# A change to a kernel

A Trainium2 kernel in raw Bass. Each change is traced through the code before it is run; then its result is given, and at the end why.

## The inputs

From the reference program:

~~~python
kernel_name = 'mk_prb_d1_jaxref_r8_0dc7c0'
_drawn_inputs = setup_inputs
def setup_inputs(seed: int=0):
    np.random.seed(seed)
    _w = jnp.asarray
    def _L0_attn_setup():
        import jax, jax.numpy as jnp
        import numpy as np
        HEADS = 16
        DIM_HEAD = 64
        RMS_EPS = 1e-12
        key = jax.random.key(seed)
        k1, k2, k3 = jax.random.split(key, 3)
        b, n, dim = (2, 256, 128)
        dim_inner = HEADS * DIM_HEAD
        x = jax.random.normal(k1, (b, n, dim), dtype=jnp.float32)
        gamma = jnp.ones((dim,), dtype=jnp.float32)
        w_qkv = jax.random.normal(k2, (dim, 3 * dim_inner), dtype=jnp.float32) * dim ** (-0.5)
        w_out = jax.random.normal(k3, (dim_inner, dim), dtype=jnp.float32) * dim_inner ** (-0.5)
        return {'x': x, 'gamma': gamma, 'w_qkv': w_qkv, 'w_out': w_out}
    _L0_attn_in = _L0_attn_setup()
    def _L0_ffn_setup():
        import jax, jax.numpy as jnp
        import numpy as np
        B, S, D, F, E = (2, 256, 128, 512, 8)
        LN_EPS = 1e-05
        def _layer_norm(x, gamma, beta):
            mu = jnp.mean(x, axis=-1, keepdims=True)
            var = jnp.mean(jnp.square(x - mu), axis=-1, keepdims=True)
            return (x - mu) * jax.lax.rsqrt(var + LN_EPS) * gamma + beta
        key = jax.random.key(seed)
        ks = jax.random.split(key, 8)
        def xavier(k, shape):
            fan_in, fan_out = (shape[-1], shape[-2])
            a = jnp.sqrt(6.0 / (fan_in + fan_out))
            return jax.random.uniform(k, shape, jnp.float32, -a, a)
        return {'tgt': jax.random.normal(ks[0], (B, S, D), jnp.float32), 'Wr': xavier(ks[1], (E, D)), 'br': jnp.zeros((E,), jnp.float32), 'W1': xavier(ks[2], (E, F, D)), 'b1': jnp.zeros((E, F), jnp.float32), 'W2': xavier(ks[3], (E, D, F)), 'b2': jnp.zeros((E, D), jnp.float32), 'gamma': jnp.ones((D,), jnp.float32), 'beta': jnp.zeros((D,), jnp.float32)}
    _L0_ffn_in = _L0_ffn_setup()
    _d = {'L0_attn_x': _L0_attn_in['x'], 'L0_attn_gamma': _L0_attn_in['gamma'], 'L0_attn_w_qkv': _L0_attn_in['w_qkv'], 'L0_attn_w_out': _L0_attn_in['w_out'], 'L0_ffn_Wr': _L0_ffn_in['Wr'], 'L0_ffn_br': _L0_ffn_in['br'], 'L0_ffn_W1': _L0_ffn_in['W1'], 'L0_ffn_b1': _L0_ffn_in['b1'], 'L0_ffn_W2': _L0_ffn_in['W2'], 'L0_ffn_b2': _L0_ffn_in['b2'], 'L0_ffn_gamma': _L0_ffn_in['gamma'], 'L0_ffn_beta': _L0_ffn_in['beta']}
    _x0 = _d['L0_attn_x']
    _d['L0_attn_x'] = jax.random.normal(jax.random.fold_in(jax.random.key(seed), 1), (4, 1024, 128), dtype=_x0.dtype)
    del _x0
    return _d
def setup_inputs(seed=0):
    import zlib
    import numpy as np
    out = dict(_drawn_inputs(seed))
    spreads = {'L0_attn_gamma': (1.0, 0.2),
     'L0_ffn_br': (0.0, 0.1),
     'L0_ffn_b1': (0.0, 0.1),
     'L0_ffn_b2': (0.0, 0.1),
     'L0_ffn_gamma': (1.0, 0.2),
     'L0_ffn_beta': (0.0, 0.1)}
    factors = {}
    for name, (base, spread) in spreads.items():
        noise = np.random.default_rng([zlib.crc32(name.encode()), seed]).standard_normal(out[name].shape)
        drawn = base * np.exp(spread * noise) if base else spread * noise
        out[name] = jnp.asarray(drawn.astype(out[name].dtype))
    for name, factor in factors.items():
        out[name] = (out[name] * factor).astype(out[name].dtype)
    return out
~~~

## The kernel

This version passes the check below. Parts that the changes do not touch are left out, as marked.

~~~python
from contextlib import ExitStack
import concourse.bass as bass
from concourse import mybir
ALU = mybir.AluOpType
ACT = mybir.ActivationFunctionType
AX_X = mybir.AxisListType.X
AX_XY = mybir.AxisListType.XY
F32 = mybir.dt.float32
F32R = mybir.dt.float32r
BF16 = mybir.dt.bfloat16
I32 = mybir.dt.int32
U32 = mybir.dt.uint32
P = 128
BANK = 512
# ... lines 15 to 19 left out
def attention_and_experts(nc, x, attn_gamma, w_qkv, w_out, w_router, b_router,
                          w1, b1, w2, b2, ffn_gamma, ffn_beta, out):
    BATCH, SEQ, D = x.shape
    EXPERTS, FF, _ = w1.shape
    HEAD = 64
    HEADS = w_out.shape[0] // HEAD
    PAIRS = HEADS // 2
    TILES = SEQ // P
    ALL_TILES = BATCH * TILES
    GROUP = BANK // P
    FT = FF // P
    SCALE = float(HEAD) ** -0.5
# ... lines 32 to 34 left out
    with ExitStack() as whole:
        def sb(ctx, name, shape, dt=F32):
            return ctx.enter_context(nc.sbuf_tensor(name, shape, dt))
        def ps(ctx, name, shape, dt=F32):
            return ctx.enter_context(nc.psum_tensor(name, shape, dt))
        def sem(name):
            return whole.enter_context(nc.semaphore(name))
        acc = sb(whole, "acc", [P, ALL_TILES, D])
        nT = sb(whole, "nT", [P, ALL_TILES * P])
        nT_hi = sb(whole, "nT_hi", [P, ALL_TILES * P], F32R)
        nT_lo = sb(whole, "nT_lo", [P, ALL_TILES * P], F32R)
        ident = sb(whole, "ident", [P, P])
# ... lines 47 to 50 left out
        wqk_hi = sb(whole, "wqk_hi", [P, 2, P], F32R)
        wqk_lo = sb(whole, "wqk_lo", [P, 2, P], F32R)
# ... lines 53 to 55 left out
        weights = sb(whole, "weights", [P, 2, ALL_TILES])
        CUT = [0, 12, ALL_TILES]
        REGIONS = len(CUT) - 1
        RT = [CUT[r + 1] - CUT[r] for r in range(REGIONS)]
        MOST = max(RT)
        REGION = [2 * n + EXPERTS - 1 for n in RT]
        FIRST_TILE = [sum(REGION[:r]) for r in range(REGIONS + 1)]
        SORTED = FIRST_TILE[REGIONS]
        ZERO_TILES = 6
        ZERO_CUT = [0, -(-REGION[0] // ZERO_TILES), SORTED // ZERO_TILES]
        assert SORTED % ZERO_TILES == 0
        sorted_x = nc.dram_tensor("sorted_x", [SORTED * P, D], F32).ap()
        sorted_y = nc.dram_tensor("sorted_y", [SORTED * P, D], F32).ap()
        x_loaded = [sem(f"x_loaded{i}") for i in range(BATCH)]
        w1_loaded = [sem(f"w1_loaded{i}") for i in range(2)]
        w2_loaded = sem("w2_loaded")
# ... lines 72 to 77 stand in the diff
        scale_ready = sem("scale_ready")
        nrm_ready = sem("nrm_ready")
        turned = sem("turned")
        act_read = sem("act_read")
        bank_free = [sem(f"bank_free{i}") for i in range(4)]
# ... lines 83 to 85 left out
        chosen_ready = sem("chosen_ready")
        counted = sem("counted")
        slots_ready = sem("slots_ready")
        scattered = [sem(f"scattered{i}") for i in range(REGIONS)]
        rows_loaded = [sem(f"rows_loaded{i}") for i in range(2)]
        rows_turned = sem("rows_turned")
        rows_hi = sem("rows_hi")
        rows_split = sem("rows_split")
# ... lines 94 to 103 left out
        def rsqrt_step(dve, n, v, y, t):
            if n == 0:
                return dve.tensor_scalar(t.bitcast(I32), v.bitcast(I32), 1, None, ALU.logical_shift_right)
            if n == 1:
                return dve.tensor_scalar(y.bitcast(I32), t.bitcast(I32), -1.0, float(0x5F3759DF), ALU.mult, ALU.add)
            if (n - 2) % 3 == 0:
                return dve.tensor_tensor(t, y, y, ALU.mult)
            if (n - 2) % 3 == 1:
                return dve.scalar_tensor_tensor(out=t, in0=t, scalar=-0.5, in1=v, op0=ALU.mult, op1=ALU.mult)
            return dve.scalar_tensor_tensor(out=y, in0=t, scalar=1.5, in1=y, op0=ALU.add, op1=ALU.mult)
# ... lines 114 to 117 left out
        def w_hi(act, hp):
            act.wait_ge(qkv_loaded, hp * 16 + 16)
            act.activation(wqk_hi[:], w_raw[:, 0:2], ACT.Copy).then_inc(wqk_hi_done, 1)
        def w_lo(dve, hp):
            dve.wait_ge(wqk_hi_done, hp + 1)
            dve.tensor_tensor(wqk_lo[:], w_raw[:, 0:2], wqk_hi[:].bitcast(F32),
                              ALU.subtract).then_inc(wqk_split, 1)
        with ExitStack() as ph1:
# ... lines 126 to 129 left out
            xn = sb(ph1, "xn", [P, ALL_TILES, D])
            nrm = sb(ph1, "nrm", [P, 2, TILES, D])
# ... lines 132 to 143 left out
            agamma = sb(ph1, "agamma", [P, 1])
            ones = sb(ph1, "ones", [P, P])
            earlier = sb(ph1, "earlier", [P, P])
            before = sb(ph1, "before", [P, EXPERTS, EXPERTS])
# ... lines 148 to 151 left out
            stats = sb(ph1, "stats", [P, MOST, 6])
            moments = sb(ph1, "moments", [P, MOST, 2])
            var2 = sb(ph1, "var2", [P, 2, MOST])
            root = sb(ph1, "root", [P, 2, MOST])
            tmp = sb(ph1, "tmp", [P, 2, MOST])
            nscale = sb(ph1, "nscale", [P, ALL_TILES])
            xnT = sb(ph1, "xnT", [P, 2, BANK])
            first_wins = sb(ph1, "first_wins", [P, EXPERTS])
            logit = [sb(ph1, f"logit{n}", [P, MOST, EXPERTS]) for n in range(2)]
            best = sb(ph1, "best", [P, 2, MOST])
            tied = sb(ph1, "tied", [P, MOST, EXPERTS])
            winner = sb(ph1, "winner", [P, MOST])
            chosen = sb(ph1, "chosen", [P, MOST, EXPERTS])
            pick = [sb(ph1, f"pick{r}", [P, 2, RT[r], EXPERTS]) for r in range(REGIONS)]
            prod = [sb(ph1, f"prod{r}", [P, 2, RT[r], EXPERTS]) for r in range(REGIONS)]
            two_f = [sb(ph1, f"two_f{r}", [P, 2, RT[r]]) for r in range(REGIONS)]
            gap = [sb(ph1, f"gap{r}", [P, RT[r]]) for r in range(REGIONS)]
            second = [sb(ph1, f"second{r}", [P, RT[r]]) for r in range(REGIONS)]
            upto = [sb(ph1, f"upto{r}", [P, EXPERTS, RT[r]]) for r in range(REGIONS)]
            totals = [sb(ph1, f"totals{r}", [P, EXPERTS, RT[r]]) for r in range(REGIONS)]
# ... lines 172 to 176 left out
            slot = sb(ph1, "slot", [P, MOST, EXPERTS])
            past = sb(ph1, "past", [P, max(REGION), EXPERTS])
            expert_f = sb(ph1, "expert_f", [P, max(REGION)])
            tile_expert = sb(ph1, "tile_expert", [P, SORTED], I32)
            rowsT_hi = sb(ph1, "rowsT_hi", [P, 2, P], F32R)
            rowsT_lo = sb(ph1, "rowsT_lo", [P, 2, P], F32R)
            rows = w2_raw[:, 0:2].rearrange("p a b -> p (a b)")[:, 0:2 * LOAD * D].rearrange(
                "p (i q d) -> p i q d", i=2, q=LOAD)
            hidden = w1_raw[:, 0:2 * FT].rearrange("p (i f) d -> p i (f d)", i=2)
            hiddenT = w1_raw[:, 2 * FT:4 * FT].rearrange("p (i f) d -> p i f d", i=2)
# ... lines 187 to 211 stand in the diff
            def has(j, i, tile):
                return i is not None or 0 <= j + tile < SORTED
            def expert_of(eng, tile):
                return eng.value_load(tile_expert[0:1, bass.ds(tile, 1)], min_val=0, max_val=EXPERTS - 1)
            def times(k, i, ring):
                return k // ring
            with nc.Block() as block:
                @block.sync
                def _(sp):
                    for b in range(BATCH):
                        sp.dma_start(acc[:, b * TILES:(b + 1) * TILES],
                                     x_tiles[:, b * TILES:(b + 1) * TILES]).then_inc(x_loaded[b], 16)
                    qkv_weights(sp, 0)
                    sp.wait_ge(set_up, 1)
# ... lines 226 to 231 left out
                    sp.wait_ge(turned, at_unit[("w2", 1)] + 1)
                    for m, (a, b, r) in enumerate(LOADS):
                        if a == FIRST_TILE[r]:
                            sp.wait_ge(scattered[r], 16 * 2 * RT[r])
# ... lines 236 to 239 left out
                def _(pool):
                    pool.memset(zeros[:], 0.0).then_inc(set_up, 1)
                    pool.memset(ident[:], 1.0)
# ... lines 243 to 248 left out
                    pool.memset(before[:], 1.0).then_inc(set_up, 1)
                    pool.wait_ge(set_up, 2)
# ... lines 251 to 253 left out
                    pool.affine_select(out=ident[:], in_=ident[:], pattern=[[1, P]], compare_op=ALU.is_equal,
                                       fill=0.0, base=0, channel_multiplier=-1).then_inc(set_up, 1)
                    pool.affine_select(out=earlier[:], in_=earlier[:], pattern=[[1, P]], compare_op=ALU.is_gt,
                                       fill=0.0, base=0, channel_multiplier=-1).then_inc(set_up, 1)
                    pool.affine_select(out=before[:], in_=before[:], pattern=[[1, EXPERTS], [-1, EXPERTS]],
                                       compare_op=ALU.is_gt, fill=0.0, base=0,
                                       channel_multiplier=0).then_inc(set_up, 1)
                    pool.tensor_copy(tile_no[:], tile_no_int[:]).then_inc(set_up, 1)
                    for r in range(REGIONS):
                        for i in range(r + 1):
                            pool.wait_ge(zeroed[i], 16 * (ZERO_CUT[i + 1] - ZERO_CUT[i]))
                        pool.wait_ge(slots_ready, r + 1)
                        for t in range(CUT[r], CUT[r + 1]):
                            for n in range(2):
                                pool.indirect_dma_start(
# ... lines 269 to 277 stand in the diff
                    w1_src = w1.rearrange("e (f p) d -> p (e f) d", p=P)
                    with nc.allow_non_contiguous_dma(reason="one column of gamma"):
                        act.dma_start(agamma[:], attn_gamma.rearrange("(p a) -> p a", a=1)).then_inc(small_loaded, 16)
                    act.dma_start(wr_raw[:], w_router).then_inc(small_loaded, 16)
# ... lines 282 to 285 left out
                        act.dma_start(w1_raw[:, i * half:(i + 1) * half],
                                      w1_src[:, i * half:(i + 1) * half]).then_inc(w1_loaded[i], 16)
                    act.dma_start(w2_raw[:], w2.rearrange("e d f -> d e f")).then_inc(w2_loaded, 16)
                    act.dma_start(b2_all[:], b2.partition_broadcast(P)).then_inc(b2_loaded, 16)
# ... lines 290 to 297 stand in the diff
                        ins.then_inc(nrm_ready, 1)
                    def evacuate(u):
                        kind, n = units[u]
                        src = bank[u % 4]
                        act.wait_ge(turned, u + 1)
                        cols = slice(n * BANK, (n + 1) * BANK)
                        if kind == "w1":
                            act.activation(w1T_hi[:, n], src[:], ACT.Copy).then_inc(act_read, 1)
                        elif kind == "n":
                            act.activation(nT[:, cols], src[:], ACT.Copy, scale=agamma[:, 0:1])
                            act.activation(nT_hi[:, cols], src[:], ACT.Copy,
                                           scale=agamma[:, 0:1]).then_inc(bank_free[u % 4], 1)
                        elif kind == "wr":
                            act.activation(wrT[:], src[:, 0:EXPERTS], ACT.Copy).then_inc(bank_free[u % 4], 1)
                        elif kind == "xn":
                            if n >= 2:
                                act.wait_ge(logits_done, n - 1)
                            act.activation(xnT[:, n % 2], src[:], ACT.Copy).then_inc(bank_free[u % 4], 1)
                        elif kind == "w2":
                            act.activation(w2T[:, n].rearrange("p f d -> p (f d)"), src[:],
                                           ACT.Copy).then_inc(bank_free[u % 4], 1)
                        elif kind == "b1":
                            act.activation(b1T[:], src[:, 0:EXPERTS * FT], ACT.Copy).then_inc(bank_free[u % 4], 1)
# ... lines 321 to 324 left out
                    for u in range(len(units)):
                        if units[u] == ("w1", 0):
                            normed(0)
                        if units[u] == ("w2", 0):
# ... lines 329 to 341 stand in the diff
                        if has(j, i, 1):
                            rows_to_hi(j + 1, k + 1)
                        if has(j, i, -1):
# ... lines 345 to 348 left out
                                                     bias=b1T[:, bass.ds(e * FT + f, 1)])
                            ins.then_inc(relu_done, 1)
                        if has(j, i, -3):
# ... lines 352 to 361 stand in the diff
                @block.vector
                def _(dve):
                    steps = [0]
                    def then(ins):
                        steps[0] += 1
                        ins.then_inc(dve_step, 1)
                        dve.wait_ge(dve_step, steps[0])
                    dve.sem_inc(rows_turned, LOAD + 1)
                    dve.sem_inc(expert_copied, 4)
                    for n in range(RESULTS):
                        dve.sem_inc(expert_stored[n], 16)
                    def statistics(r):
                        for t in range(RT[r]):
                            if t == 0 or (CUT[r] + t) % TILES == 0:
                                dve.wait_ge(x_loaded[(CUT[r] + t) // TILES], 16)
                            ins = dve.bn_stats(stats[:, t], acc[:, CUT[r] + t])
                        then(ins)
                        for t in range(RT[r]):
                            ins = dve.bn_aggr(moments[:, t], stats[:, t])
                        then(ins)
                    def layernorm(r):
                        n = RT[r]
                        tiles = slice(CUT[r], CUT[r + 1])
                        var, y, t = var2[:, :, 0:n], root[:, :, 0:n], tmp[:, :, 0:n]
                        dve.tensor_scalar(mean[:, tiles], moments[:, 0:n, 0], 1.0, None, ALU.mult)
                        dve.tensor_scalar(var[:, 0], moments[:, 0:n, 1], LN_EPS, None, ALU.add)
                        then(dve.tensor_scalar(var[:, 1], moments[:, 0:n, 1], float(D), TINY, ALU.mult, ALU.max))
                        for step in range(RSQRT_STEPS):
                            then(rsqrt_step(dve, step, var, y, t))
                        then(dve.tensor_scalar(rstd[:, tiles], y[:, 0], 1.0, None, ALU.mult))
                        for g in range(CUT[r] // GROUP, CUT[r + 1] // GROUP):
                            for i in range(g * GROUP, (g + 1) * GROUP):
                                ins = dve.tensor_scalar(xn[:, i], acc[:, i], mean[:, i:i + 1], rstd[:, i:i + 1],
                                                        ALU.subtract, ALU.mult)
                            ins.then_inc(xn_ready, 1)
                        then(dve.tensor_tensor(t[:, 0], y[:, 1], var[:, 1], ALU.mult))
                        then(dve.tensor_tensor(t[:, 0], t[:, 0], y[:, 0], ALU.mult))
                        then(dve.tensor_scalar(t[:, 0], t[:, 0], RMS_EPS, None, ALU.max))
                        then(dve.reciprocal(t[:, 1], t[:, 0]))
                        dve.tensor_scalar(nscale[:, tiles], t[:, 1], float(D) ** 0.5, None,
                                          ALU.mult).then_inc(scale_ready, 1)
                    def lower(e):
                        u = at_unit[("w1", e)]
                        dve.wait_ge(act_read, w1_units.index(u) + 1)
                        dve.tensor_tensor(w1T_lo[:, e], bank[u % 4][:], w1T_hi[:, e].bitcast(F32),
                                          ALU.subtract).then_inc(bank_free[u % 4], 1)
                    def router(r):
# ... lines 409 to 412 left out
                        dve.wait_ge(logits_done, CUT[r + 1] // GROUP)
                        then(dve.tensor_tensor(bias, lbank[:, 0:n], br_all[:].unsqueeze(1).broadcast_to(over),
                                               ALU.add))
                        for place, values in ((0, bias), (1, rest)):
                            top, mine = best[:, place, 0:n], pick[r][:, place]
                            then(dve.tensor_reduce(top, values, AX_X, ALU.max))
                            then(dve.tensor_tensor(ties, values, top.unsqueeze(2).broadcast_to(over), ALU.is_equal))
                            then(dve.tensor_tensor(ties, ties, first_wins[:].unsqueeze(1).broadcast_to(over),
                                                   ALU.mult))
                            then(dve.tensor_reduce(won, ties, AX_X, ALU.max))
                            then(dve.tensor_tensor(mine, ties, won.unsqueeze(2).broadcast_to(over), ALU.is_equal))
                            if place == 0:
                                then(dve.scalar_tensor_tensor(out=rest, in0=mine, scalar=LOWEST, in1=bias,
                                                              op0=ALU.mult, op1=ALU.add))
                        dve.tensor_tensor(chosen[:, 0:n], pick[r][:, 0], pick[r][:, 1],
                                          ALU.add).then_inc(chosen_ready, 1)
                        dve.tensor_tensor(gap[r][:], best[:, 1, 0:n], best[:, 0, 0:n],
                                          ALU.subtract).then_inc(exp_asked, 1)
                    def places(r):
                        n = RT[r]
                        toks = slice(CUT[r], CUT[r + 1])
                        put, at = upto[r], slot[:, 0:n]
                        dve.wait_ge(counted, r + 1)
                        dve.tensor_copy(totals[r][:], tbank_counts(1, r).rearrange("p t e -> p e t"))
                        then(dve.tensor_copy(at, tbank_counts(0, r)))
                        then(dve.tensor_tensor_scan(put[:].rearrange("p e t -> p (e t)"),
                                                    restart[r][:].rearrange("p e t -> p (e t)"),
                                                    totals[r][:].rearrange("p e t -> p (e t)"),
                                                    0.0, ALU.mult, ALU.add))
                        then(dve.tensor_scalar(tiles_int[:], put[:, :, n - 1], 1.0 / P,
                                               (P - 1) / P - 0.5 + 0.5 / P, ALU.mult, ALU.add))
                        then(dve.tensor_copy(tiles_of[:], tiles_int[:]))
                        then(dve.tensor_tensor(small[:], before[:], tiles_of[:].unsqueeze(1).broadcast_to(
                            [P, EXPERTS, EXPERTS]), ALU.mult))
                        then(dve.tensor_reduce(base[:], small[:], AX_X, ALU.add))
                        then(dve.tensor_tensor(ends[r][:], base[:], tiles_of[:], ALU.add))
                        then(dve.tensor_scalar(base[:], base[:], float(P), float(FIRST_TILE[r] * P), ALU.mult, ALU.add))
                        then(dve.tensor_tensor(put[:], put[:], totals[r][:], ALU.subtract))
                        then(dve.tensor_tensor(put[:], put[:], base[:].unsqueeze(2).broadcast_to(
                            [P, EXPERTS, n]), ALU.add))
                        then(dve.tensor_tensor(at, at, put[:].rearrange("p e t -> p t e"), ALU.add))
                        then(dve.tensor_tensor(prod[r][:], pick[r][:], at.unsqueeze(1).broadcast_to(
# ... lines 455 to 470 stand in the diff
                        then(dve.tensor_tensor(weights[:, 1, toks], second[r][:], weights[:, 0, toks], ALU.mult))
                    statistics(0)
                    layernorm(0)
                    statistics(1)
                    dve.wait_ge(small_loaded, 16 * 4)
                    dve.wait_ge(set_up, 6)
                    router(0)
                    places(0)
# ... lines 479 to 499 stand in the diff
                        if has(j, i, 1):
                            rows_to_lo(j + 1, k + 1)
                        if has(j, i, 0):
                            dve.wait_ge(hidden_done, j + 1)
                            dve.tensor_copy(hidden[:, k % 2], bank[k % 2][:]).then_inc(hidden_copied, 1)
                        if has(j, i, -2):
                            dve.wait_ge(expert_stored[(k - 2) % RESULTS], times(k - 2, i, RESULTS) * 16 + 16)
                            dve.wait_ge(expert_out, j - 1)
# ... lines 508 to 513 stand in the diff
                    def turn(u):
                        kind, n = units[u]
                        if u >= 4:
                            pe.wait_ge(bank_free[u % 4], freed(u - 4))
                        dst = bank[u % 4]
                        if kind == "w1":
                            if n % (EXPERTS // 2) == 0:
                                pe.wait_ge(w1_loaded[n // (EXPERTS // 2)], 16)
                            for f in range(FT):
                                ins = pe.transpose(dst[:, f * P:(f + 1) * P], w1_raw[:, n * FT + f], ident[:])
                        elif kind == "w2":
                            if n == 0:
                                pe.wait_ge(w2_loaded, 16)
                            for f in range(FT):
                                ins = pe.transpose(dst[:, f * P:(f + 1) * P], w2_raw[:, n, f * P:(f + 1) * P],
                                                   ident[:])
                        elif kind == "wr":
                            ins = pe.transpose(dst[:, 0:EXPERTS], wr_raw[:], ident[0:EXPERTS, 0:EXPERTS])
                        elif kind == "b1":
                            ins = pe.transpose(dst[:, 0:EXPERTS * FT], b1_raw[:],
                                               ident[0:EXPERTS * FT, 0:EXPERTS * FT])
                        else:
                            b = n // per_batch
                            if kind == "xn":
# ... lines 538 to 540 left out
                            for q in range(GROUP):
                                t = n * GROUP + q
                                src = xn[:, t] if kind == "xn" else nrm[:, b % 2, t % TILES]
                                ins = pe.transpose(dst[:, q * P:(q + 1) * P], src, ident[:])
                        ins.then_inc(turned, 1)
                    def logits(g):
                        u = at_unit[("xn", g)]
                        r = 1 if g >= GROUPS0 else 0
                        pe.wait_ge(bank_free[u % 4], freed(u))
                        if g == GROUPS0:
                            pe.wait_ge(chosen_ready, 1)
                        for q in range(GROUP):
                            ins = pe.matmul(lbank[:, g * GROUP + q - CUT[r]], xnT[:, g % 2, q * P:(q + 1) * P], wrT[:],
                                            start=True, stop=True)
                        ins.then_inc(logits_done, 1)
                    def count(r):
                        pe.wait_ge(chosen_ready, r + 1)
                        pe.matmul(tbank_counts(0, r), earlier[:], chosen[:, 0:RT[r]], start=True, stop=True)
                        pe.matmul(tbank_counts(1, r), ones[:], chosen[:, 0:RT[r]], start=True, stop=True).then_inc(counted, 1)
                    pe.wait_ge(small_loaded, 16 * 4)
                    pe.wait_ge(set_up, 5)
# ... lines 562 to 568 stand in the diff
                        if kind == "xn" and n not in (0, GROUPS0):
                            logits(n - 1)
                        if kind == "xn" and n in (GROUPS0 - 1, ALL_GROUPS - 1):
                            logits(n)
# ... lines 573 to 578 stand in the diff
                        m, n = load_of[j]
                        if n == 0:
                            pe.wait_ge(rows_loaded[m % 2], m // 2 * 16 + 16)
# ... lines 582 to 587 stand in the diff
                            e_out = tile_experts[j - 2]
                        if k == 0 and i is None:
                            turn_rows(0, 0, None)
                        if has(j, i, 1):
                            turn_rows(j + 1, k + 1, i)
                        if has(j, i, -1):
                            pe.wait_ge(hidden_copied, j)
                            for f in range(FT):
                                ins = pe.transpose(bank[2 + (k - 1) % 2][:, f * P:(f + 1) * P],
                                                   hidden[:, (k - 1) % 2, f * P:(f + 1) * P], ident[:])
                            ins.then_inc(hidden_turned, 1)
                        if has(j, i, 0):
                            pe.wait_ge(rows_split, j + 1)
                            w_hi = w1T_hi[:, bass.ds(e_in, 1)].rearrange("p e f -> p (e f)")
                            w_lo = w1T_lo[:, bass.ds(e_in, 1)].rearrange("p e f -> p (e f)")
                            pe.matmul(bank[k % 2][:], rowsT_hi[:, k % 2], w_hi, start=True, stop=False)
                            pe.matmul(bank[k % 2][:], rowsT_hi[:, k % 2], w_lo, start=False, stop=False)
                            pe.matmul(bank[k % 2][:], rowsT_lo[:, k % 2], w_hi, start=False,
                                      stop=True).then_inc(hidden_done, 1)
                        if has(j, i, -2):
                            pe.wait_ge(relu_done, j - 1)
                            pe.wait_ge(expert_copied, j - 3 + 4)
                            for f in range(FT):
                                ins = pe.matmul(obank[k % 2][:], hiddenT[:, (k - 2) % 2, f],
# ... lines 612 to 617 stand in the diff
        attn_consts = sem("attn_consts")
        max_scores = sem("max_scores")
        max_taken = sem("max_taken")
        misc_ready = sem("misc_ready")
# ... lines 622 to 645 left out
        with ExitStack() as ph2:
# ... lines 647 to 650 left out
            v_hi = [sb(ph2, f"v_hi{i}", [P, TILES, 2, HEAD + 1], F32R) for i in range(2)]
            v_lo = [sb(ph2, f"v_lo{i}", [P, TILES, 2, HEAD], F32R) for i in range(2)]
            RING = 6
            PROBS = 4
            probs = sb(ph2, "probs", [P, PROBS, BANK])
# ... lines 656 to 662 left out
            scale = sb(ph2, "scale", [HEAD, 2, BANK])
# ... lines 664 to 671 left out
            places = sb(ph2, "places", [P, 2 * GROUP], U32)
# ... lines 673 to 778 left out
            with nc.Block() as block:
                @block.sync
                def _(sp):
# ... lines 782 to 833 left out
                    for p in range(BATCH):
                        sp.wait_ge(y_added, n_y((PAIRS - 1) * BATCH + p, 1) + 3)
                        sp.dma_start(out_tiles[:, p * TILES:(p + 1) * TILES],
                                     acc[:, p * TILES:(p + 1) * TILES]).then_inc(stored, 16)
                    sp.wait_ge(stored, 16 * BATCH)
                @block.gpsimd
                def _(pool):
# ... lines 841 to 850 left out
                    pool.tensor_copy(ident16[:], ident[:]).then_inc(attn_consts, 1)
# ... lines 852 to 854 left out
                    for kind, g, c, _ in order:
                        if kind == "gather" and g:
# ... lines 857 to 860 left out
                            pool.sem_inc(waited, 1)
                            pool.indirect_dma_start(
                                two_y[:, n], None, sorted_y,
                                bass.IndirectOffsetOnAxis(ap=places[:, n:n + 1], axis=0)).then_inc(gathered, 16)
# ... lines 865 to 872 left out
                def _(act):
                    act.sem_inc(probs_ready, 2)
                    def project(p, n, u):
# ... lines 876 to 878 left out
                        if n < 4:
                            dst, cols = (q_a, k_a)[n // 2][i], slice(n % 2 * BANK, (n % 2 + 1) * BANK)
                            for s in range(2):
                                act.activation(dst[s][0:HEAD, cols], src[s * HEAD:(s + 1) * HEAD, :],
                                               ACT.Copy).then_inc(hi_done, 1)
                        else:
                            t = (n - 4) * GROUP
                            act.activation(v_hi[i][:, t:t + GROUP, :, 0:HEAD],
                                           src[:].rearrange("p (t s c) -> p t s c", s=2, c=HEAD),
                                           ACT.Copy).then_inc(v_hi_done, 1)
                    def shifts(g, half, u):
                        act.wait_ge(misc_ready, u + 1)
                        act.activation(shift[:, half], misc_ps[u % 2][0:GROUP, 0:P], ACT.Copy,
                                       scale=-1.0).then_inc(shift_turned, 1)
                    for kind, g, c, u in order:
                        if kind == "score":
# ... lines 895 to 899 left out
                            for p, ring in ((probs, PROBS), (p_hi, RING)):
                                ins = act.activation(p[:, n_chunk(g, c) % ring, 0:width],
                                                     score_ps[n_chunk(g, c) % 2][:, 0:width], ACT.Exp,
                                                     scale=SCALE)
# ... lines 904 to 910 left out
                        elif kind == "pv_low" and c in LAST:
# ... lines 912 to 916 left out
                            act.activation(raw[:, g % 2, half], head_ps[0:HEAD + 1, cols],
                                           ACT.Copy).then_inc(raw_out, 1)
                @block.vector
                def _(dve):
                    def project(p, n, u):
# ... lines 922 to 932 left out
                        for s in range(2):
# ... lines 934 to 936 left out
                            ins = dve.tensor_tensor(lo, src[s * HEAD:(s + 1) * HEAD, :], hi, ALU.subtract)
# ... lines 938 to 947 left out
                    def combine(hp, part):
# ... lines 949 to 957 left out
                        elif step in ("first", "second"):
# ... lines 959 to 961 left out
                            ins = dve.scalar_tensor_tensor(out=one, in0=two_y[:, n * GROUP + q],
# ... lines 963 to 976 left out
                        elif step == "gamma":
                            ins = dve.tensor_tensor(x_row[:], x_row[:], fgamma[:].unsqueeze(1).broadcast_to(
                                [P, GROUP, D]), ALU.mult)
                        elif step == "beta":
                            ins = dve.tensor_tensor(x_row[:], x_row[:], fbeta[:].unsqueeze(1).broadcast_to(
                                [P, GROUP, D]), ALU.add)
                        else:
                            toks = slice(hp * GROUP, (hp + 1) * GROUP)
                            ins = dve.tensor_tensor(acc[:, toks], acc[:, toks], x_row[:], ALU.add)
# ... lines 986 to 990 left out
                    def normalise(g, half):
# ... lines 992 to 994 left out
                        dve.tensor_tensor(heads[s * HEAD:(s + 1) * HEAD, cols], raw[0:HEAD, s, half], scale[:, half],
                                          ALU.mult).then_inc(normalised, 1)
                    def add_y(p, n, u):
                        tile0 = p % BATCH * TILES + n * GROUP
                        toks = slice(tile0, tile0 + GROUP)
# ... lines 1000 to 1002 left out
                        dve.tensor_tensor(acc[:, toks], misc_ps[u % 2][:].rearrange("p (t d) -> p t d", t=GROUP),
                                          acc[:, toks], ALU.add).then_inc(y_added, 1)
                    dve.sem_inc(pv_done, RING)
                    dve.sem_inc(y_added, 2)
# ... lines 1007 to 1025 left out
                def _(pe):
# ... lines 1027 to 1039 left out
                    def project(p, n, u):
                        toks = (p % BATCH) * SEQ
# ... lines 1042 to 1078 left out
                    def shifts(g, half, u):
                        dst = misc_bank(u)
                        pe.wait_ge(max_taken, n_max(g, HALF_MAX[half]) + 1)
                        pe.transpose(dst[0:GROUP, 0:P], row_max[:, g % 2, half * GROUP:(half + 1) * GROUP],
                                     ident[:]).then_inc(misc_ready, 1)
# ... lines 1084 to 1148 left out
def kernel(**inputs):
# ... lines 1150 to 1155 left out
    for name in _INS:
        a = _np.ascontiguousarray(inputs[name])
        arrays[f"in_{name}_dram"] = a
        args.append(nc.dram_tensor(f"in_{name}_dram", a.shape, _mybir.dt.from_np(a.dtype), kind="ExternalInput").ap())
    for i, (shape, dtype) in enumerate(_OUTS):
        dt = _mybir.dt.from_np(_np.dtype(dtype))
        args.append(nc.dram_tensor(f"out_{i}_dram", shape, dt, kind="ExternalOutput").ap())
# ... lines 1163 to 1166 left out
~~~

## The check

Each version is built for the chip and then run in the instruction-level simulator with its race detector on. The run must end, and the outputs must be finite and agree with the reference within bounds. A version can fail by a data race, a semaphore race, a deadlock, NaN or inf, wrong values, a read of memory that it has not written, or a refusal by the build. The simulator fills memory that was never written with NaN and refuses most reads of bytes that still belong to an earlier tile.

## Change 1, to the kernel above

~~~diff
--- before.py
+++ after.py
@@ -72,6 +72,10 @@
         small_loaded = sem("small_loaded")
         b2_loaded = sem("b2_loaded")
         set_up = sem("set_up")
+        experts_known = sem("experts_known")
+        spare_turned = sem("spare_turned")
+        spare_copied = sem("spare_copied")
+        nrm_scaled = sem("nrm_scaled")
         zeroed = [sem(f"zeroed{i}") for i in range(REGIONS)]
         dve_step = sem("dve_step")
         xn_ready = sem("xn_ready")
@@ -187,25 +191,40 @@
             result = sb(ph1, "result", [P, RESULTS, D])
             bank = [ps(ph1, f"bank{i}", [P, BANK]) for i in range(4)]
             obank = [ps(ph1, f"obank{i}", [P, D]) for i in range(2)]
-            lbank = ps(ph1, "lbank", [P, MOST, EXPERTS])
             tbank = ps(ph1, "tbank", [P, BANK])
-            turned_rows = [tbank[:, 0:P], lbank[:].rearrange("p t e -> p (t e)")[:, 0:P]]
-            assert 2 * MOST * EXPERTS <= BANK
+            spare = ps(ph1, "spare", [P, BANK])
+            lbank = tbank[:, 0:MOST * EXPERTS].rearrange("p (t e) -> p t e", e=EXPERTS)
+            turned_rows = [tbank[:, 0:P], tbank[:, P:2 * P]]
+            assert 3 * MOST * EXPERTS <= BANK
             per_batch = TILES // GROUP
             GROUPS0 = RT[0] // GROUP
+            EARLY = 4
             ALL_GROUPS = ALL_TILES // GROUP
             units = ([("wr", 0), ("b1", 0)] + [("xn", g) for g in range(GROUPS0)]
                      + [("w1", e) for e in range(4)] + [("w2", e) for e in range(4)]
                      + [("xn", g) for g in range(GROUPS0, ALL_GROUPS)] + [("w2", e) for e in range(4, EXPERTS)]
-                     + [("n", g) for g in range(4)] + [("w1", e) for e in range(4, EXPERTS)]
-                     + [("n", g) for g in range(4, ALL_GROUPS)])
+                     + [("w1", e) for e in range(4, EXPERTS)] + [("n", g) for g in range(EARLY)])
             at_unit = {unit: u for u, unit in enumerate(units)}
             w1_units = [u for u, (kind, _) in enumerate(units) if kind == "w1"]
             def tbank_counts(n, r):
                 w = MOST * EXPERTS
-                return tbank[:, n * w:n * w + RT[r] * EXPERTS].rearrange("p (t e) -> p t e", e=EXPERTS)
+                return tbank[:, (n + 1) * w:(n + 1) * w + RT[r] * EXPERTS].rearrange("p (t e) -> p t e", e=EXPERTS)
             def freed(u):
                 return u // 4 + 1
+            BESIDE = {}
+            def at_step(j, kind, *n):
+                BESIDE.setdefault(j, []).append((kind, *n))
+            for g in range(EARLY, ALL_GROUPS):
+                j = 1 + 3 * (g - EARLY)
+                at_step(j, "scale", g, 0)
+                at_step(j + 1, "scale", g, 1)
+                at_step(j + 2, "turn", g)
+                at_step(j + 3, "copy", g)
+                at_step(j + 4, "copy_hi", g)
+            at_step(14, "experts", 1)
+            at_step(15, "weights", 1)
+            at_step(15, "wqk_hi", 0)
+            at_step(16, "wqk_lo", 0)
             def expert_steps(eng, step):
                 for j in range(SORTED + 3):
                     step(j, j, None)
@@ -269,9 +288,12 @@
                                     sorted_x, bass.IndirectOffsetOnAxis(ap=slots[:, n, t:t + 1], axis=0),
                                     xn[:, t], None).then_inc(scattered[r], 16)
                     for g in range(ALL_GROUPS):
-                        u = at_unit[("n", g)]
                         cols = slice(g * BANK, (g + 1) * BANK)
-                        pool.wait_ge(bank_free[u % 4], freed(u))
+                        if g < EARLY:
+                            u = at_unit[("n", g)]
+                            pool.wait_ge(bank_free[u % 4], freed(u))
+                        else:
+                            pool.wait_ge(spare_copied, g - EARLY + 1)
                         pool.tensor_tensor(nT_lo[:, cols], nT[:, cols], nT_hi[:, cols].bitcast(F32), ALU.subtract)
                 @block.scalar
                 def _(act):
@@ -290,8 +312,6 @@
                     def normed(b):
                         act.wait_ge(xn_ready, (b + 1) * per_batch)
                         act.wait_ge(scale_ready, 1 if (b + 1) * TILES <= CUT[1] else 2)
-                        if b >= 2:
-                            act.wait_ge(turned, at_unit[("n", (b - 1) * per_batch - 1)] + 1)
                         for t in range(TILES):
                             ins = act.activation(nrm[:, b % 2, t], xn[:, b * TILES + t], ACT.Copy,
                                                  scale=nscale[:, b * TILES + t:b * TILES + t + 1])
@@ -329,13 +349,13 @@
                             exponentials(0)
                         if units[u] == ("w2", 4):
                             normed(1)
-                        if units[u] == ("w1", 4):
-                            normed(2)
-                            normed(3)
+                        if units[u] == ("n", 0):
                             exponentials(1)
                         evacuate(u)
                     def step(j, k, i):
                         if has(j, i, -1):
+                            if j - 1 == FIRST_TILE[1]:
+                                act.wait_ge(experts_known, 1)
                             e = expert_of(act, j - 1)
                         if k == 0 and i is None:
                             rows_to_hi(0, 0)
@@ -352,10 +372,19 @@
                             act.wait_ge(expert_copied, j - 2 + 4)
                             act.dma_start(sorted_y[bass.ds((j - 3) * P, P), :],
                                           result[:, k % RESULTS]).then_inc(expert_stored[k % RESULTS], 16)
+                        for kind, *n in BESIDE.get(j, ()):
+                            if kind == "copy":
+                                act.wait_ge(spare_turned, n[0] - EARLY + 1)
+                                act.activation(nT[:, n[0] * BANK:(n[0] + 1) * BANK], spare[:], ACT.Copy,
+                                               scale=agamma[:, 0:1])
+                            elif kind == "copy_hi":
+                                act.activation(nT_hi[:, n[0] * BANK:(n[0] + 1) * BANK], spare[:], ACT.Copy,
+                                               scale=agamma[:, 0:1]).then_inc(spare_copied, 1)
+                            elif kind == "wqk_hi":
+                                w_hi(act, 0)
                     def rows_to_hi(j, k):
                         act.wait_ge(rows_turned, j + 1 + (LOAD + 1))
                         act.activation(rowsT_hi[:, k % 2], turned_rows[k % 2], ACT.Copy).then_inc(rows_hi, 1)
-                    w_hi(act, 0)
                     act.wait_ge(set_up, 7)
                     act.sem_inc(waited, 1)
                     expert_steps(act, step)
@@ -455,16 +484,17 @@
                             [P, 2, n, EXPERTS]), ALU.mult))
                         then(dve.tensor_reduce(two_f[r][:], prod[r][:], AX_X, ALU.add))
                         dve.tensor_copy(slots[:, :, toks], two_f[r][:]).then_inc(slots_ready, 1)
-                    def experts_and_weights(r):
-                        toks = slice(CUT[r], CUT[r + 1])
+                    def experts_of(r):
                         n = REGION[r]
                         over = [P, n, EXPERTS]
                         dve.wait_ge(set_up, 6)
                         then(dve.tensor_tensor(past[:, 0:n], tile_no[:, 0:n].unsqueeze(2).broadcast_to(over),
                                                ends[r][:].unsqueeze(1).broadcast_to(over), ALU.is_ge))
                         then(dve.tensor_reduce(expert_f[:, 0:n], past[:, 0:n], AX_X, ALU.add))
-                        then(dve.tensor_scalar(tile_expert[:, FIRST_TILE[r]:FIRST_TILE[r + 1]], expert_f[:, 0:n],
-                                               float(EXPERTS - 1), None, ALU.min))
+                        dve.tensor_scalar(tile_expert[:, FIRST_TILE[r]:FIRST_TILE[r + 1]], expert_f[:, 0:n],
+                                          float(EXPERTS - 1), None, ALU.min).then_inc((set_up, experts_known)[r], 1)
+                    def weights_of(r):
+                        toks = slice(CUT[r], CUT[r + 1])
                         dve.wait_ge(exp_done, r + 1)
                         then(dve.tensor_scalar(gap[r][:], second[r][:], 1.0, None, ALU.add))
                         then(dve.reciprocal(weights[:, 0, toks], gap[r][:]))
@@ -479,21 +509,22 @@
                     for e in range(4):
                         lower(e)
                     layernorm(1)
-                    experts_and_weights(0)
+                    experts_of(0)
+                    weights_of(0)
                     router(1)
-                    places(1)
-                    experts_and_weights(1)
-                    dve.sem_inc(set_up, 1)
                     for e in range(4, EXPERTS):
                         lower(e)
+                    places(1)
+                    dve.wait_ge(set_up, 7)
                     dve.wait_ge(b2_loaded, 16)
-                    w_lo(dve, 0)
                     def rows_to_lo(j, k):
                         dve.wait_ge(rows_hi, j + 1)
                         dve.tensor_tensor(rowsT_lo[:, k % 2], turned_rows[k % 2], rowsT_hi[:, k % 2].bitcast(F32),
                                           ALU.subtract).then_inc(rows_split, 1)
                     def step(j, k, i):
                         if has(j, i, -2):
+                            if j - 2 == FIRST_TILE[1]:
+                                dve.wait_ge(experts_known, 1)
                             e = expert_of(dve, j - 2)
                         if k == 0 and i is None:
                             rows_to_lo(0, 0)
@@ -508,6 +539,20 @@
                             dve.tensor_tensor(result[:, (k - 2) % RESULTS], obank[k % 2][:],
                                               b2_all[:, bass.ds(e, 1)].rearrange("p e d -> p (e d)"),
                                               ALU.add).then_inc(expert_copied, 1)
+                        for kind, *n in BESIDE.get(j, ()):
+                            if kind == "scale":
+                                g, half = n
+                                for q in (2 * half, 2 * half + 1):
+                                    t = g * GROUP + q
+                                    ins = dve.tensor_scalar(nrm[:, g // 2 % 2, t % TILES], xn[:, t],
+                                                            nscale[:, t:t + 1], None, ALU.mult)
+                                ins.then_inc(nrm_scaled, 1)
+                            elif kind == "experts":
+                                experts_of(1)
+                            elif kind == "weights":
+                                weights_of(1)
+                            elif kind == "wqk_lo":
+                                w_lo(dve, 0)
                     expert_steps(dve, step)
                 @block.tensor
                 def _(pe):
@@ -562,7 +607,7 @@
                     for u, (kind, n) in enumerate(units):
                         if (kind, n) == ("w1", 0):
                             count(0)
-                        if (kind, n) == ("n", 0):
+                        if (kind, n) == ("n", 1):
                             pe.wait_ge(slots_ready, 1)
                             count(1)
                         turn(u)
@@ -573,6 +618,7 @@
                     for u in range(len(units) - 4, len(units)):
                         pe.wait_ge(bank_free[u % 4], freed(u))
                     pe.wait_ge(set_up, 7)
+                    pe.wait_ge(slots_ready, 2)
                     pe.sem_inc(waited, 1)
                     tile_experts = {}
                     def turn_rows(j, k, i):
@@ -582,6 +628,8 @@
                         pe.transpose(turned_rows[k % 2], rows[:, m % 2, n], ident[:]).then_inc(rows_turned, 1)
                     def step(j, k, i):
                         if has(j, i, 0):
+                            if j == FIRST_TILE[1]:
+                                pe.wait_ge(experts_known, 1)
                             tile_experts[k] = expert_of(pe, j)
                             e_in = tile_experts[k]
                         if has(j, i, -2):
@@ -612,6 +660,16 @@
                                                 w2T[:, bass.ds(e_out, 1), f].rearrange("p e d -> p (e d)"),
                                                 start=(f == 0), stop=(f == FT - 1))
                             ins.then_inc(expert_out, 1)
+                        for kind, *n in BESIDE.get(j, ()):
+                            if kind == "turn":
+                                g = n[0]
+                                pe.wait_ge(nrm_scaled, 2 * (g - EARLY) + 2)
+                                if g > EARLY:
+                                    pe.wait_ge(spare_copied, g - EARLY)
+                                for q in range(GROUP):
+                                    ins = pe.transpose(spare[:, q * P:(q + 1) * P],
+                                                       nrm[:, g // 2 % 2, (g * GROUP + q) % TILES], ident[:])
+                                ins.then_inc(spare_turned, 1)
                     expert_steps(pe, step)
         wout_loaded = sem("wout_loaded")
         mask_zeroed = sem("mask_zeroed")
~~~

### Trace

1. The diff, in order.
- New semaphores: `experts_known`, `spare_turned`, `spare_copied`, `nrm_scaled`.
- PSUM: the separate `lbank` tensor goes. `lbank` becomes `tbank` columns 0:160, counts move to 160:320 and 320:480, and `turned_rows` becomes `tbank[:, 0:P]` and `tbank[:, P:2 * P]`. `spare` is new.
- Units: w1 4..7 come before n 0..3, and n 4..7 leave the list. `BESIDE` schedules them inside expert steps.
- Pool: `nT_lo` waits on `spare_copied` for g >= 4.
- ACT: `normed(2)` and `normed(3)` go with their `turned` wait. `exponentials(1)` moves to ("n",0), `w_hi` to step 15, and copies of `spare` are added.
- DVE: `experts_and_weights` is split, with region 1 at steps 14 and 15. `places(1)` follows `lower(4..7)`, the 7th `set_up` comes from `experts_of(0)`, scaling runs beside experts, and `w_lo` is at step 16.
- PE: `count(1)` at ("n",1), a wait for `slots_ready` 2, `experts_known` at tile 31, and transposes into `spare`.

2. Sizes. MOST = 20, RT = [12, 20], REGION = [31, 47], FIRST_TILE = [0, 31, 78]. The assert 3*160 = 480 <= 512 holds. PSUM tensors: 4 + 2 + `tbank` + `spare` = 8, the same number as before, so eight banks suffice.

3. Does `bank_free` still count correctly? There are 2+3+4+4+5+4+4+4 = 30 units, and n 0..3 are u = 26..29. Bank 2 is used at u = 2,6,...,26, seven times, and `freed(26)` = 7. Each unit adds one increment, with w1 units adding theirs in `lower`. PE waits for u-4 before each reuse. The Pool waits match.

4. Start-up deadlock? DVE runs `router(1)`, `lower(4..7)`, then `places(1)`, which needs `counted` 2. PE issues `count(1)` before u = 27 after `chosen_ready` 2, which `router(1)` gives. ACT's `exponentials(1)` asks only for `router(1)`. `lower(7)` needs ACT's eighth w1 copy, before ("n",0). No cycle.

5. `set_up` 7. `experts_of(0)` first waits `set_up` 6 and then adds one, so the seventh increment cannot stand in for a Pool one. Tile 31 is first read after `experts_known` on PE, ACT and DVE. DVE makes it in step 14, before any tile-31 read. The write covers `tile_expert` columns 31:78, while the readers then use columns near 14.

6. Data overlay in `tbank` before the experts. Can `logits(3)` overwrite what `places(0)` reads? The columns are disjoint. The bank is shared, but w2 0 (u = 9) needs `bank_free[1]` >= 2 from `lower(0)`, which DVE issues after `places(0)`; logits(3) comes later on PE. `count(1)` waits `chosen_ready` 2, after DVE has read `lbank`. The first `turn_rows` waits `slots_ready` 2, after `places(1)`. Every product there uses `start=True, stop=True`, so cleared has_written bits lose no sum. This phase is ordered by whole bank.

7. `nrm` reuse. g = 4 is scaled at DVE step 1 into slot 0, which PE read for n 0,1. DVE has by then passed `rows_to_lo`, which needs `rows_hi`, which needs a `rows_turned` increment from a PE transpose issued after all units. MATMULs complete in program order. Slots: g 4,5 use 0; g 6,7 use 1. Nothing is overwritten early.

8. `spare` trips.
- g = 4: scale at steps 1 and 2, turn at 3 (`nrm_scaled` >= 2), copy at 4, copy_hi at 5.
- g = 5: turn at 6 waits `spare_copied` 1 from ACT step 5, whose needs are PE step 5 and DVE step 4.
- g = 7: scale 10 and 11, turn 12 (`nrm_scaled` >= 8), copy 13, copy_hi 14, `spare_copied` 4.
- ACT runs copy before copy_hi in its FIFO, so Pool's wait covers both `nT` and `nT_hi`. `weights_of(1)` at step 15 needs `exp_done` 2, already issued. `w_lo` at 16 needs ACT's step 15. None of these blocks.

9. `turned_rows` in the loop. Before, the two slots were in `tbank` and `lbank`, two banks. Now both are in `tbank`, bytes 0:512 and 512:1024 of one 2 KiB bank. Is PE's write of one slot ordered after the reads of the other?
- PE step j starts with `turn_rows(j + 1, k + 1, i)`. Its body waits only on `rows_loaded` when n == 0, then transposes.
- `pe.wait_ge(rows_split, j + 1)`, which would cover tile j, comes after it in the same step.
- Before it, PE step j-1 waited `rows_split` >= j, covering tile j-1 only. That protects the same slot, not the other one.

10. Could another wait close it? Take j = 10. Before `turn_rows(11)` PE has passed, in step 9: `hidden_copied` >= 9 (DVE step 8), `rows_split` >= 10 (tile 9, DVE step 8), `relu_done` >= 8 (ACT step 8), `expert_copied` >= 10 (older results), and for the turn of g = 6 `nrm_scaled` >= 6 (DVE step 8) and `spare_copied` >= 2 (ACT step 8). Tile 10's reads are `rows_to_hi(10)` in ACT step 9 and `rows_to_lo(10)` in DVE step 9, and none of those waits reaches them. So the PE write to columns 128:256 and the ACT or DVE read of columns 0:128 are unordered, on all 128 partitions.

11. The first trip, j = 0, shows it most plainly. PE issues `turn_rows(0)` and at once `turn_rows(1)`, with no wait on ACT between them. ACT starts `rows_to_hi(0, 0)` as soon as the first completes, while the second writes the same bank. At the readers, ACT's `rows_to_hi(j+1)` needs only `rows_turned`, so it can also read the bank while DVE runs `rows_to_lo(j)`.

12. Does disjointness of columns excuse this? The Trainium skill, on PSUM, says two engines in one bank and 32-partition quadrant at once raise a collision even at different addresses, reads against reads included, and asks for semaphores by bank. The bytes are ordered correctly, so a purely byte-level detector would see nothing here.

13. Weighing. Counts, deadlocks, scheduling and the new `spare` path close. What remains is the packing of both `turned_rows` slots into `tbank`, with PE free to write one while ACT or DVE reads the other from the first expert step onward. The forecast is a PSUM bank conflict. The doubt is whether the detector judges by bank or by byte; by byte, the version would pass.

Verdict before the run: it fails with a data race (chance of passing: 37 in 100).

### Result

The version failed with a data race.

~~~text
PsumBankConflict: PSUM bank conflict (core 0): Activation READ(tbank) and the earlier PE WRITE(tbank) both use PSUM bank 6, partitions 0-31, and nothing orders them: the earlier instruction is PE instruction #152 and engine Activation is only synchronized with PE instructions through #151.
Prior Instruction I-6060 :  PE Matmult out=[dt.float32@tbank_set+128:[[512, 128], [1, 128]]] in=[dt.float32@ident_set:[[128, 128], [1, 128]], dt.float32@w2_raw_set+128:[[4096, 128], [1, 128]]] start_tensor_calc=True stop_tensor_calc=True is_transpose=True tile_size=(128, 128) tile_position=(0, 0)  update:S[rows_turned]++1
Current Instruction I-466 : ACT Activation wait:S[rows_turned]>=5 out=[dt.float32r@rowsT_hi_set:[[256, 128], [1, 128]]] in=[dt.float32@tbank_set:[[512, 128], [1, 128]], 0, 1, 0] func=ActivationFunctionType.Copy  update:S[rows_hi]++1
~~~

## Trying a fix

Step 11 found it: in PsumBankConflict, I-6060 is PE's `turn_rows(1)` at `tbank` offset 128, while I-466 is ACT's `rows_to_hi(0, 0)` after `rows_turned>=5`. The repair must order the shared bank 6: waiting for `rows_split` before each next transpose covers both readers.

~~~diff
--- before.py
+++ after.py
@@ -638,4 +638,5 @@
                             turn_rows(0, 0, None)
                         if has(j, i, 1):
+                            pe.wait_ge(rows_split, j + 1)
                             turn_rows(j + 1, k + 1, i)
                         if has(j, i, -1):
~~~

PE now writes tile j+1 only after DVE split tile j, itself after ACT's read. ACT reads j+1 only after that write, so ACT and DVE are also ordered. `rows_to_lo(j)` needs only the transpose PE already issued, so no wait cycle appears, and the later wait still serves the last tile. Columns and bank count stay unchanged. The remaining risk is a hidden fault in the `spare` or `experts_known` path, which the first run never reached. Chance of passing: 82 in 100.

The patched version passed the check.

The run confirms the order that the added wait supplies; the patched version was not run on a chip. The patch cures the fault: DVE's `rows_split` increment for tile j follows both readers of that tile. It gives up the overlap of PE's transpose of tile j + 1 with the reads of tile j. The later wait in the same step now matters only for the last tile. The `spare` and `experts_known` paths passed too.

## Why change 1 failed

The deciding rule is order by PSUM bank and 32-partition quadrant, not by address. It comes from the message's own wording and from the Trainium skill's PSUM page.

Before the change the second row slot was in `lbank`, a separate tensor and bank, so PE could fill one slot while ACT or DVE read the other. For PSUM, the existing `rows_split` wait, which also orders the products that read `rowsT_hi` and `rowsT_lo`, then only had to protect reuse of the same slot.

A chip would be exposed as well: the PSUM page reports `PSUM_COLLISION` and mostly wrong read data when such accesses coincide.

The trace in hindsight. The forecast before the first run was right. Steps 9 to 12 hold, and step 11 named the pair that the message prints, on the first trip. The doubt that step 13 leaves open is settled: the checker judges by bank, although the two accesses touch disjoint columns. The recounts hold: 30 units, `freed(26)` = 7, REGION 31 and 47, `nrm_scaled` 8 for g = 7, and `bank_free[1]` 2 at u = 9. Step 4 on `exponentials(1)` and step 8 on `exp_done` rest partly on a body that is left out. The second exposure noted in step 11, ACT and DVE reading one bank together, is closed in the patched version by the same wait, since tile j + 1 is not transposed until DVE has finished tile j.

To carry over. When a change packs two ping-pong PSUM slots into one bank, check, where the slots share 32-partition quadrants, that the writer of one slot is ordered against every other engine's reads of the other slot, and that two reading engines are ordered against each other. Waits that cover only reuse of the same slot no longer suffice.
